# A change to a kernel

A Trainium2 kernel in raw Bass. Each change is traced through the code before it is run; then its result is given, and at the end why.

## The kernel

This version passes the check below. Parts that the changes do not touch are left out, as marked.

~~~python
from contextlib import ExitStack
import concourse.bass as bass
from concourse import mybir
ALU = mybir.AluOpType
ACT = mybir.ActivationFunctionType
AX = mybir.AxisListType
F32 = mybir.dt.float32
F32R = mybir.dt.float32r
BF16 = mybir.dt.bfloat16
F16 = mybir.dt.float16
I32 = mybir.dt.int32
U32 = mybir.dt.uint32
U8 = mybir.dt.uint8
P = 128
TOP = 2
# ... lines 16 to 18 left out
RING = 4
class Steps:
    def __init__(self, eng, sem, per_tile=0):
        self.eng, self.sem, self.per_tile, self.base, self.n = eng, sem, per_tile, 0, 0
    def tile(self, i):
        assert self.n in (0, self.per_tile), (self.n, self.per_tile)
        self.base, self.n = i * self.per_tile, 0
    def done(self, ins):
        self.n += 1
        ins.then_inc(self.sem, 1)
        self.eng.wait_ge(self.sem, self.base + self.n)
def gnn_program(nc, A, out):
    x, src, dst = A["x"], A["src"], A["dst"]
    N, F = x.shape
    E = src.shape[0]
    T = (N + P - 1) // P
    NP = T * P
    LAST = N - (T - 1) * P
    EC = (E + P - 1) // P
    EG = (EC + P - 1) // P
    HC = A["L1_gnn_W_conv"].shape[1]
    HL = A["L1_gnn_W_lin"].shape[1]
    NE, _, H = A["L3_gnn_w1"].shape
# ... lines 42 to 44 left out
    BANK = 512
    NB = (NP + BANK - 1) // BANK
    TPB = BANK // P
    FIELDS, BITS = 6, 3
    FW = 528
    UNROLL = 4
# ... lines 51 to 65 stand in the diff
    a_rev = nc.dram_tensor("counts_dst_on_rows", (T, P, T * P), F32, kind="Internal").ap()
    a_fwd2 = nc.dram_tensor("rests_src_on_rows", (T, P, T * P), F32, kind="Internal").ap()
    a_rev2 = nc.dram_tensor("rests_dst_on_rows", (T, P, T * P), F32, kind="Internal").ap()
    xbuf = nc.dram_tensor("expert_rows_in", (TRASH + TOP * NP, F), F32, kind="Internal").ap()
    ybuf = nc.dram_tensor("expert_rows_out", (YCH * P, F), F32, kind="Internal").ap()
    with ExitStack() as ctx:
        def sb(name, shape, dt=F32):
            return ctx.enter_context(nc.sbuf_tensor(name, shape, dt))
        sems = {}
        def S(name):
            if name not in sems:
                sems[name] = ctx.enter_context(nc.semaphore(name))
            return sems[name]
        X = sb("X", [P, T, F])
        blk = [sb(f"blk{n}", [P, T * P], F32R) for n in range(2)]
# ... lines 81 to 104 left out
        ndst = sb("ndst", [P, T])
        dis = sb("dis", [P, T])
# ... lines 107 to 113 stand in the diff
        G2 = sb("G2", [P, F])
        V = sb("V", [P, F])
# ... lines 116 to 140 left out
        def view(buf, at, n, dt):
            w = 2 if dt in (F32, I32, U32) else 1
            v = buf[:, at:at + n * w]
            return (v if dt == BF16 else v.bitcast(dt)), at + n * w
# ... lines 145 to 151 stand in the diff
        band_rows = [rg(f"band_rows{n}", [P, NP], F32R) for n in range(2)]
        band_cols = [blk[1], rblk]
        outdeg_by = rg("outdeg_by", [P, T, T])
        at = 0
        iota_f, at = view(xsb, at, FW, F16)
        iota_p, at = view(xsb, at, P, F16)
        src_rows_i, at = view(xsb, at, EG * P, I32)
        dst_rows_i, at = view(xsb, at, EG * P, I32)
        src_rows, at = view(xsb, at, EG * P, F32)
        dst_rows, at = view(xsb, at, EG * P, F32)
        chunk_lo, at = view(xsb, at, EG * 32, F32)
        chunk_hi, at = view(xsb, at, EG * 32, F32)
        chunk_id, at = view(xsb, at, EG * P, F32)
        in_band, at = view(xsb, at, EG * P, F32)
# ... lines 166 to 185 stand in the diff
        one_s = one_s.rearrange("p (b s) -> p b s", b=UNROLL)
        one_d, at = view(xsa, at, UNROLL * P, BF16)
        one_d = one_d.rearrange("p (b s) -> p b s", b=UNROLL)
        assert at <= UNROLL * (FW + 2 + P)
# ... lines 190 to 192 left out
        XSb = xsb_scope.enter_context(nc.sbuf_tensor("xsb", [P, T, PARTS, F], F32R))
# ... lines 194 to 198 left out
        mw = over.enter_context(nc.sbuf_tensor("expert_weights", [P, T * PARTS * F * 2], BF16))
        over.close()
        def cut(buf, at, shape, dt=F32):
# ... lines 202 to 208 left out
        at = 0
        top_val, at = cut(mx, at, (T, TOP))
        top_idx, at = cut(mx, at, (T, TOP), U32)
        idxf, at = cut(mx, at, (T, TOP))
        gap, at = cut(mx, at, (T,))
        OH1, at = cut(mx, at, (T, NE))
        chosen, at = cut(mx, at, (T, NE), BF16)
        before_tile, at = cut(mx, at, (T + 1, NE), BF16)
        rk, at = cut(mx, at, (TOP, T))
        slot, at = cut(mx, at, (TOP, T))
        keep, at = cut(mx, at, (TOP, T))
        ecnt, at = cut(mx, at, (NE,))
        eint, at = cut(mx, at, (NE,), I32)
        eincl, at = cut(mx, at, (NE,))
        ebase, at = cut(mx, at, (NE,))
        ecol, at = cut(mx, at, (2,))
        assert at <= 10240
        w1s, w2s, xin, xTs, hTs, yout, b2s, ring = ([] for _ in range(8))
        for base, lot, room in ((mw, ((w1s, (KF, H), RING), (w2s, (HT, F), RING)), T * PARTS * F * 2),
                                (mx, ((xin, (F,), RING), (yout, (F,), RING), (b2s, (F,), RING), (xTs, (F,), 2),
                                      (hTs, (HT, P), 2)), 10240)):
# ... lines 230 to 239 left out
        for n in range(4):
            v, _ = cut(mw, 2 * n * TOP * F, (TOP, F))
            ring.append(v)
        at = 8 * TOP * F
        SQ, at = cut(mw, at, (T, F))
        out_stats, at = cut(mw, at, (T, 6))
        out_mv, at = cut(mw, at, (T, 2))
        out_r, at = cut(mw, at, (T,))
        bn_r, at = cut(mw, at, (KF,))
        assert at <= T * PARTS * F * 2
        psum = ctx.enter_context(nc.psum_tensor("psum", [P, 8, BANK], F32))
# ... lines 251 to 257 left out
        def digit(n):
            return digits[:, n % 2, :].bitcast(U8).rearrange("p (c b) -> p c b", b=4)[:, :, n // 2]
        def of_field(v, n):
            return v[:, n * FW:(n + 1) * FW]
# ... lines 262 to 267 stand in the diff
        SIGNALS = {
            "scaled": ["l0", "h2b"], "part0": ["split", "l0", "l1", "h1a", "h1b", "h2a", "h2b"],
            "summed": ["l0", "l1", "h1a", "h1b", "h2a", "h2b", "l3"],
            "g_turned": ["l0", "l1", "h1b", "l3"], "pre": ["l0", "l1", "l3"], "x_turned": ["l0", "l1", "l3"],
# ... lines 272 to 275 left out
        SIGNALS["part1"] = SIGNALS["part0"]
        SIGNALS["sum_read"] = SIGNALS["low"] = SIGNALS["summed"]
        SIGNALS["gT"], SIGNALS["xT"] = SIGNALS["g_turned"], SIGNALS["x_turned"]
# ... lines 279 to 286 stand in the diff
            pass
        def tiles(e, body):
            pipeline(e, [(0, body)])
        def pipeline(e, stages, whole=None):
            depth = max(lag for lag, _ in stages)
            def turn(it, par, known):
                todo = [(lambda f=f, lag=lag: f(it(lag), (par + lag) % 2)) for lag, f in stages
                        if not known or 0 <= it(lag) < T]
                if whole is None:
                    for f in todo:
                        f()
                else:
                    whole(it, par, todo, known)
            pairs = (T - depth) // 2
            for n in range(depth):
                turn(lambda lag, n=n: n - lag, n % 2, True)
            with e.Fori(0, pairs) as j:
                for u in range(2):
                    turn(lambda lag, u=u: 2 * j + (depth + u - lag), (depth + u) % 2, False)
            for n in range(depth + 2 * pairs, T + depth):
                turn(lambda lag, n=n: n - lag, n % 2, True)
        def sync_moe(e):
            def expert_of(c):
                return e.value_load(etab[0:1, bass.ds(c, 1)], min_val=0, max_val=NE - 1)
            def load_rows(c, n):
                e.dma_start(xin[n], xbuf[bass.ds(c * P, P), :]).then_inc(S(f"rows_in{n}"), 16)
# ... lines 313 to 316 left out
                e.dma_start(w2s[n], A["L3_gnn_w2"][bass.ds(ex, 1), :, :].rearrange("a (k p) f -> p (a k) f", p=P))\
                    .then_inc(S(f"w2_in{n}"), 16)
# ... lines 319 to 325 stand in the diff
                load_w1(ex, c)
# ... lines 327 to 346 left out
            carry_wait(e)
# ... lines 348 to 350 left out
            for g in range(T // SPLIT):
                e.wait_ge(S("out_made"), (g + 1) * SPLIT)
                lo, hi = g * SPLIT, min((g + 1) * SPLIT, T - 1)
# ... lines 354 to 358 left out
        def pe_moe(e):
            for h in range(HT):
                mm = e.transpose(psum[:, 5, h * NE:(h + 1) * NE], b1rows[:, h * P:(h + 1) * P], identF[0:NE, 0:NE])
# ... lines 362 to 364 left out
            for q in range(-(-T // tpb)):
                lo, hi = q * tpb, min(T, (q + 1) * tpb)
# ... lines 367 to 615 left out
        def _(e):
# ... lines 617 to 630 left out
            e.sem_inc(S("edges_loaded"), 1)
# ... lines 632 to 648 left out
            load(col["a"][:, :], A["L2_gnn_a"].rearrange("(p a) -> p a", a=1).to_broadcast([P, 1]))
            def zero_rows(buf, c, n):
# ... lines 651 to 663 stand in the diff
            def store_cols(i, par):
                e.wait_ge(S("band_turned"), TURNS * (i + 1) + 1)
                e.dma_start(a_fwd[bass.ds(i, 1), :, :].rearrange("a p c -> p (a c)"), band_cols[par][:, :].bitcast(F32))\
                    .then_inc(S(f"cols_stored_{par}"), 16)
            pipeline(e, [(1, store_rows), (2, store_cols)])
# ... lines 669 to 675 stand in the diff
            with e.If(is_heavy > 0):
                with e.Fori(0, T) as b:
# ... lines 678 to 683 left out
                            .then_inc(S("rest_stored"), 16)
# ... lines 685 to 717 stand in the diff
            phase_end(e, "load")
            e.wait_ge(S("rows_float"), 2)
            e.wait_ge(S("ident_set"), 1)
            for g in range(EG):
                e.transpose(psum[:, 0, g * P:(g + 1) * P], src_rows[:, g * P:(g + 1) * P], identF[:, :])
                mm = e.transpose(psum[:, 1, g * P:(g + 1) * P], dst_rows[:, g * P:(g + 1) * P], identF[:, :])
            mm.then_inc(S("edges_turned"), 1)
            e.wait_ge(S("chunk_ends"), 2)
            for g in range(EG):
                e.matmul(psum[0:32, 2, g * P:(g + 1) * P], chunk_lo[:, g * 32:(g + 1) * 32], identF[:, :],
                         start=True, stop=True)
                mm = e.matmul(psum[0:32, 3, g * P:(g + 1) * P], chunk_hi[:, g * 32:(g + 1) * 32], identF[:, :],
                              start=True, stop=True)
            mm.then_inc(S("chunk_rows"), 1)
            e.wait_ge(S("band_cols_ready"), 2)
            for k in range(2):
# ... lines 734 to 743 stand in the diff
                        for q in range(2)]
                for o, lo, hi in cuts:
                    e.matmul(o, zrow[:, 0:P], zrow[:, 0:hi - lo], start=True, stop=True)
                def groups(lo, hi):
                    with e.Fori(lo, hi) as g:
                        for u in range(UNROLL):
                            if u == 0:
                                e.wait_ge(S("targets_ready"), g + 1)
                            e.wait_ge(S("sources_ready"), UNROLL * g + u + 1)
                            for o, lo, hi in cuts:
                                mm = e.matmul(o, one_d[:, u, :], one_s[:, u, lo:hi], start=False, stop=True,
                                              skip_group_check=True)
                            mm.then_inc(S("onehots_used"), 1)
                groups(before, middle)
                if side:
                    side()
                groups(middle, upto)
                e.matmul(psum[:, 2 * par + 1, BANK - 1:BANK], zrow[:, 0:P], zrow[:, 0:1], start=True, stop=True)\
                    .then_inc(S("band_summed"), 1)
# ... lines 763 to 769 stand in the diff
                        for k, t in enumerate(tiles_):
                            o = k % 3 * TURNED
                            mm = e.matmul(psum[:, s + k // 3, o:o + TURNED], band_rows[par][:, t * P:(t + 1) * P],
                                          identR[:, :], start=True, stop=True)
                        mm.then_inc(S("band_transposed"), 1)
                return do
# ... lines 776 to 789 stand in the diff
            phase_end(e, "checked")
# ... lines 791 to 798 stand in the diff
                        w = min(BANK, NP - q * BANK)
                        e.matmul(psum[:, q, 0:w], zrow[:, 0:P], zrow[:, 0:w], start=True, stop=True)
                    with e.Fori(UNROLL * before, UNROLL * upto) as k:
                        e.wait_ge(S("wide_ready"), (FIELDS + 1) * (k + 1))
                        for q in range(NB):
                            w = min(BANK, FIELDS * FW - q * BANK)
                            mm = e.matmul(psum[:, q, 0:w], one_d[:, 0, :], wide_s[:, q * BANK:q * BANK + w],
                                          start=False, stop=True, skip_group_check=True)
                        mm.then_inc(S("wide_used"), 1)
# ... lines 808 to 810 left out
                    for n in range(2):
                        for r in range(ROUNDS):
                            e.wait_ge(S("rest_turned"), 2 * ROUNDS * b + ROUNDS * n + r)
                            for t in range(r * ROUND, min(T, (r + 1) * ROUND)):
# ... lines 815 to 818 left out
                                mm = e.matmul(psum[:, 0, o:o + TURNED], v, identR[:, :], start=True, stop=True)
                            mm.then_inc(S("rest_transposed"), 1)
            phase_end(e, "rests")
# ... lines 822 to 828 stand in the diff
                        e.wait_ge(S("tile_sum_read"), past(ph, "sum_read") + i - 1)
# ... lines 830 to 837 stand in the diff
                                carry_wait(e)
                                for k2 in range(T):
                                    rest = e.matmul(o, rblk[:, k2 * P:(k2 + 1) * P], XS[:, k2, :, 0:Fw],
# ... lines 841 to 844 left out
                    if own:
                        mm = e.matmul(o, identR[:, 0:P],
                                      XS[:, bass.ds(i, 1), :, 0:Fw].rearrange("p a s f -> p (a s) f"),
                                      start=False, stop=True)
                    mm.then_inc(S("tile_summed"), 1)
# ... lines 850 to 857 left out
            def turn(ph, need, sig, o, a, nt):
                def step(i, par):
                    e.wait_ge(S("tile_" + need), past(ph, need) + i + 1)
                    v = a[par] if isinstance(a, list) else a
                    for k in range(nt):
                        mm = e.transpose(o[:, k * P:(k + 1) * P], v[:, k * P:(k + 1) * P], identF[:, :])
                    mm.then_inc(S("tile_" + sig), 1)
                return step
            def dense(ph, need, sig, o, pairs):
                def step(i, par):
# ... lines 868 to 874 left out
                    for n_, (l, r) in enumerate(pairs):
                        mm = e.matmul(v, l, r, start=(n_ == 0), stop=(n_ == len(pairs) - 1))
# ... lines 877 to 906 left out
        def _(e):
# ... lines 908 to 910 left out
            def read_words(b, par):
                e.wait_ge(S("band_summed"), b + 1)
                if not (isinstance(b, int) and b < 2):
                    e.wait_ge(S("digits_cut"), 2 * (b - 1))
# ... lines 915 to 917 left out
            def out_rounds(lo, hi):
                def do(b, par):
                    if lo == 0:
                        e.wait_ge(S(f"cols_stored_{par}"), 8 * (b - par))
                    for r in range(lo, hi):
                        e.wait_ge(S("band_transposed"), TURNS * b + r + 1)
                        s, tiles_ = turned_tiles(par, r)
                        n, banks = min(len(tiles_), 3), -(-len(tiles_) // 3)
                        turned = psum[:, s:s + banks, 0:n * TURNED].rearrange("p g (t c) -> p g t c", c=TURNED)
                        e.activation(outdeg_by[:, bass.ds(b, 1), r * TURN:r * TURN + n * banks]
                                     .rearrange("p a (g t) -> p (a g) t", t=n), turned[:, :, :, P], ACT.Copy)
                        e.activation(band_cols[par][:, r * TURN * P:(r * TURN + n * banks) * P]
# ... lines 930 to 936 stand in the diff
            with e.If(is_heavy > 0):
                with e.Fori(0, T) as b:
                    e.wait_ge(S("rest_stored"), 64 * b)
                    e.wait_ge(S("wide_summed"), b + 1)
                    e.activation(band_rows[0][:, :], psf[:, 0:NP], ACT.Copy).then_inc(S("plane0_made"), 1)
                    for n in range(2):
                        for r in range(ROUNDS):
                            w = min(T, (r + 1) * ROUND) - r * ROUND
                            e.wait_ge(S("rest_transposed"), 2 * ROUNDS * b + ROUNDS * n + r + 1)
                            e.activation(band_cols[n][:, r * ROUND * P:(r * ROUND + w) * P]
                                         .rearrange("p (t c) -> p t c", c=P),
                                         psum[:, 0, 0:w * TURNED].rearrange("p (t c) -> p t c", c=TURNED)[:, :, 0:P],
                                         ACT.Copy).then_inc(S("rest_turned"), 1)
                    e.activation(outdeg_by[:, bass.ds(b, 1), :].rearrange("p a t -> p (a t)"),
                                 psum[:, 7, 0:2 * T].rearrange("p (t two) -> p t two", two=2)[:, :, 0],
                                 ACT.Copy).then_inc(S("rest_degrees"), 1)
# ... lines 953 to 955 left out
            def split_a(ph, need, a, XS, w):
                def do(i, par):
                    e.wait_ge(S("tile_" + need), past(ph, need) + i + 1)
                    e.activation(XS[:, bass.ds(i, 1), 0, 0:w].rearrange("p a f -> p (a f)"), pick(a, par), ACT.Copy)\
                        .then_inc(S("tile_part0"), 1)
                return do
            def low(ph, w, scale):
                def do(i, par):
                    e.wait_ge(S("tile_summed"), past(ph, "summed") + i + 1)
                    e.wait_ge(S("tile_sum_read"), past(ph, "sum_read") + i)
                    e.activation(Lo[:, 0:w], agg[par][:, w:2 * w], ACT.Copy, scale=scale[:, bass.ds(i, 1)])\
                        .then_inc(S("tile_low"), 1)
                return 1, do
            def copy(ph, need, sig, o, a, func=ACT.Copy, **kw):
                def do(i, par):
                    e.wait_ge(S("tile_" + need), past(ph, need) + i + 1)
                    e.activation(o, pick(a, par), func, **kw).then_inc(S("tile_" + sig), 1)
# ... lines 973 to 1002 left out
        def _(e):
# ... lines 1004 to 1024 left out
            ends = scr1[:, 0:2 * EG]
# ... lines 1026 to 1028 left out
            e.tensor_copy(chunk_lo.rearrange("p (g b) -> p g b", g=EG),
                          ends[:, 0:EG].unsqueeze(2).to_broadcast([P, EG, 32])).then_inc(S("chunk_ends"), 1)
            e.tensor_copy(chunk_hi.rearrange("p (g b) -> p g b", g=EG),
                          ends[:, EG:2 * EG].unsqueeze(2).to_broadcast([P, EG, 32])).then_inc(S("chunk_ends"), 1)
# ... lines 1033 to 1039 left out
            st.done(e.scalar_tensor_tensor(scol, fcol, float(-FW), srccol, ALU.mult, ALU.add))
            st.done(e.tensor_scalar(icol, icol, 1, None, ALU.bitwise_and))
            st.done(e.scalar_tensor_tensor(icol, fcol, 4.0, icol, ALU.mult, ALU.subtract))
# ... lines 1043 to 1048 stand in the diff
            B = slice(0, 32)
            st.done(e.tensor_scalar(in_band[B, :], psum[B, 2, :], bandcol[B, 3:4], None, ALU.is_le))
# ... lines 1051 to 1064 left out
            br = bandrow[0:1, :]
            st.done(e.tensor_copy(br[:, 0:64], psum[0:1, 4, 0:64]))
            st.done(e.tensor_tensor(scr1[0:1, 0:32], br[:, 32:64], br[:, 0:32], ALU.subtract))
            groups = words[0][0:1, 0:32]
            st.done(e.tensor_scalar(groups, scr1[0:1, 0:32], float(UNROLL - 1), None, ALU.add))
# ... lines 1070 to 1134 stand in the diff
                st.done(e.tensor_reduce(outdeg[:, :], outdeg_by[:, :, :].rearrange("p b t -> p t b"), AX.X, ALU.add))
            sum_outdeg()
            st.done(e.tensor_reduce(totals[:, 0:1], outdeg[:, :], AX.X, ALU.add))
            st.done(e.tensor_reduce(totals[:, 1:2], indeg[:, :], AX.X, ALU.add))
            e.sem_inc(S("degrees_summed"), 1)
            e.wait_ge(S("edges_summed"), 1)
            st.done(e.tensor_copy(totals[:, :], psum[:, 0, 0:2]))
            st.done(e.tensor_tensor(heavy[0:1, 0:1], totals[0:1, 0:1], totals[0:1, 1:2], ALU.is_lt))
            phase_end(e, "checked")
# ... lines 1144 to 1150 stand in the diff
                    e.wait_ge(S("plane1_made"), b + 1)
            phase_end(e, "rests")
# ... lines 1153 to 1158 left out
            e.sem_inc(S("degrees_read"), 1)
# ... lines 1160 to 1165 left out
            def split_v(ph, a, XS, w, i):
                e.wait_ge(S("tile_part0"), past(ph, "part0") + i + 1)
                e.tensor_tensor(XS[:, bass.ds(i, 1), 1, 0:w].rearrange("p a f -> p (a f)"), a,
                                XS[:, bass.ds(i, 1), 0, 0:w].rearrange("p a f -> p (a f)").bitcast(F32),
                                ALU.subtract).then_inc(S("tile_part1"), 1)
            def read_sum(ph, i, par, w, scale, o=None):
                e.wait_ge(S("tile_low"), past(ph, "low") + i + 1)
                e.scalar_tensor_tensor((G if o is None else o)[:, 0:w], agg[par][:, 0:w], tcol(scale, i), Lo[:, 0:w],
                                       ALU.mult, ALU.add).then_inc(S("tile_sum_read"), 1)
# ... lines 1175 to 1203 left out
                st0.done(e.tensor_tensor(V[:, :], pD[par], bc["l0"][:, :], ALU.add))
# ... lines 1205 to 1264 left out
            def l3_x4(i, par):
                e.wait_ge(S("tile_pre"), past("l3", "pre") + i + 1)
                e.wait_ge(S("tile_x4_kept"), past("l3", "x4_kept") + i)
                e.tensor_tensor(V[:, :], pD[0], bc["gc"][:, :], ALU.add).then_inc(S("tile_x4_made"), 1)
            def l3_top(i, par):
                st4.tile(i)
                e.wait_ge(S("tile_logits"), past("l3", "logits") + i + 1)
                st4.done(e.tensor_tensor(U[:, 0:NE], pD2[par][:, 0:NE], bgb[:, :], ALU.add))
                carry_wait(e)
                st4.done(e.max(max8[:, :], U[:, 0:NE]))
                carry_wait(e)
# ... lines 1276 to 1278 left out
                e.wait_ge(S("tile_top"), past("l3", "top") + i + 1)
# ... lines 1280 to 1282 left out
        def _(e):
            e.memset(identF[:, :], 0.0).then_inc(S("pool_cleared"), 1)
            e.wait_ge(S("pool_cleared"), 1)
            e.affine_select(out=identF[:, :], in_=identF[:, :], compare_op=ALU.not_equal, fill=1.0, base=0,
                            pattern=[[-1, P]], channel_multiplier=1).then_inc(S("ident_set"), 1)
            e.iota(iota_f, [[1, FW]], base=0, channel_multiplier=0, allow_small_or_imprecise_dtypes=True)\
                .then_inc(S("iotas_set"), 1)
            e.iota(iota_p, [[1, P]], base=0, channel_multiplier=0, allow_small_or_imprecise_dtypes=True)\
                .then_inc(S("iotas_set"), 1)
            e.iota(chunk_id, [[1, EG * P]], base=0, channel_multiplier=0, allow_small_or_imprecise_dtypes=True)\
# ... lines 1293 to 1299 stand in the diff
            e.memset(valid[:, :], 1.0).then_inc(S("masks_set"), 1)
            e.wait_ge(S("masks_set"), 3)
            e.affine_select(out=triB[:, :], in_=triB[:, :], compare_op=ALU.is_gt, fill=0.0, base=0,
                            pattern=[[1, P]], channel_multiplier=-1).then_inc(S("masks_set"), 1)
            e.affine_select(out=vmask[:, :], in_=vmask[:, :], compare_op=ALU.is_ge, fill=0.0, base=LAST - 1,
                            pattern=[[0, P]], channel_multiplier=-1).then_inc(S("masks_set"), 1)
            e.affine_select(out=valid[:, :], in_=valid[:, :], compare_op=ALU.is_ge, fill=0.0, base=N - 1,
                            pattern=[[-P, T]], channel_multiplier=-1).then_inc(S("masks_set"), 1)
            e.iota(iota_e[:, :], [[1, NE]], base=0, channel_multiplier=0, allow_small_or_imprecise_dtypes=True)\
                .then_inc(S("masks_set"), 1)
            e.iota(trash[:, :, :], [[NP, TOP], [P, T]], base=TRASH, channel_multiplier=1,
                   allow_small_or_imprecise_dtypes=True).then_inc(S("masks_set"), 1)
# ... lines 1312 to 1314 left out
            e.wait_ge(S("masks_set"), 9)
            phase_end(e, "load")
# ... lines 1317 to 1329 stand in the diff
                e.tensor_copy(indeg[:, bass.ds(b, 1)], words[par][:, FW:FW + 1]).then_inc(S("degree_kept"), 1)
                if not (isinstance(b, int) and b < 2):
# ... lines 1332 to 1344 stand in the diff
            for n in (nsrc, ndst, dis):
# ... lines 1346 to 1349 left out
            def norm_tile(ph, lag):
                def body(i, par):
                    e.wait_ge(S("tile_moments"), past(ph, "moments") + i + 1)
                    carry_wait(e)
# ... lines 1354 to 1362 left out
            norm_tile("l0", 2)
            norm_tile("l1", 3)
# ... lines 1365 to 1367 left out
            norm_tile("h2b", 1)
            def l3_own(i, par):
                e.wait_ge(S("tile_x_turned"), past("l3", "x_turned") + i)
# ... lines 1371 to 1397 left out
~~~

## The check

Each version is built for the chip and then run in the instruction-level simulator with its race detector on. The run must end, and the outputs must be finite and agree with the reference within bounds. A version can fail by a data race, a semaphore race, a deadlock, NaN or inf, wrong values, a read of memory that it has not written, or a refusal by the build. The simulator fills memory that was never written with NaN and refuses most reads of bytes that still belong to an earlier tile. The race detector takes semaphore waits and drains, with what follows from them, as order. Queue order serves between TensorE's matmuls and transposes, except in the row-tile case below; on another engine it does not order a compute instruction's write after an earlier compute instruction's read, whatever the distance. It also counts as data races, when nothing orders them, two engines on one PSUM bank and 32-partition quadrant, reads included; two matmuls from different row tiles of one tiling mode into one bank and quadrant; and two Pool instructions in which different Q7 cores both read or both write the same 16 partitions, the cores being counted from each operand's start partition. A wait on an engine's compute instruction covers its earlier compute instructions. Most reads of SBUF or PSUM bytes last written under another tensor's name are refused, padding included.

## Change 1, to the kernel above

~~~diff
--- before.py
+++ after.py
@@ -51,15 +51,15 @@
     TURN = 6
     TURNS = -(-T // TURN)
     SPLIT = 5
+    CUT = (T + 1) // 2 * P
     ROUND = 3
     TURNED = P + 2
     ROUNDS = -(-T // ROUND)
     MAXCH = TOP * N // P + NE
     MAXCH = -(-MAXCH // RING) * RING
-    ZROWS = 12
-    NCH = -(-(MAXCH + RING) // ZROWS) * ZROWS
-    YROWS = -(-NCH // (3 * (T // 2 - 1)))
-    YCH = YROWS * 3 * (T // 2 - 1)
+    ZROWS = -(-(MAXCH + RING) // (T - 3))
+    NCH = MAXCH + RING
+    YCH = ZROWS * (T - 3)
     TRASH = NCH * P
     assert FIELDS * FW >= N and FW == 16 * 33 and T % 2 == 1 and T % SPLIT == 0 and NCH <= P and F == 256 and HC == P
     a_fwd = nc.dram_tensor("counts_src_on_rows", (T, P, T * P), F32, kind="Internal").ap()
@@ -107,7 +107,7 @@
         dinv = sb("dinv", [P, T])
         binv = sb("binv", [P, T])
         mhalf = sb("mhalf", [P, T])
-        tab = sb("tab", [1, 4, 32], I32)
+        tab = sb("tab", [1, 32], I32)
         heavy = sb("heavy", [1, 1], I32)
         totals = sb("totals", [P, 2])
         G = sb("G", [P, F])
@@ -145,7 +145,7 @@
         region = ExitStack()
         def rg(name, shape, dt=F32):
             return region.enter_context(nc.sbuf_tensor(name, shape, dt))
-        xsb = rg("counts_scratch", [P, 19200], BF16)
+        xsb = rg("counts_scratch", [P, 20480], BF16)
         xsa = rg("onehots", [P, UNROLL * (FW + 2 + P)], BF16)
         digits = rg("digits", [P, 2, FW], I32)
         wide_s = rg("wide_onehots", [P, FIELDS * FW], BF16)
@@ -166,20 +166,18 @@
         scr1, at = view(xsb, at, EG * P, F32)
         bandcol, at = view(xsb, at, 8, F32)
         bandrow, at = view(xsb, at, 5 * 32, F32)
-        band_at, at = view(xsb, at, 32, F32)
         dcol, at = view(xsb, at, EG * P, F32)
         scol, at = view(xsb, at, EG * P, F32)
         fcol, at = view(xsb, at, EG * P, F32)
         srccol, at = view(xsb, at, EG * P, F32)
         icol, at = view(xsb, at, EG * P, I32)
-        pairs_d = [None, None]
-        for n in range(2):
-            v, at = view(xsb, at, 2 * EG * P, F16)
-            pairs_d[n] = v.rearrange("p (c two) -> p c two", two=2)
+        v, at = view(xsb, at, 2 * EG * P, F16)
+        pairs_d = v.rearrange("p (c two) -> p c two", two=2)
+        nodes, at = view(xsb, at, NP, F16)
         words = [None, None]
         for n in range(2):
             words[n], at = view(xsb, at, FW + 2, I32)
-        assert at <= 19200
+        assert at <= 20480
         wcol = src_rows
         one_w = FW + 2
         one_s, at = view(xsa, 0, UNROLL * one_w, BF16)
@@ -262,6 +260,11 @@
         def turned_tiles(b_par, r):
             s = 4 + 2 * ((TURNS * b_par + r) % 2)
             return s, range(r * TURN, min(T, (r + 1) * TURN))
+        def groups_of(e, b):
+            v = e.value_load(tab[0:1, bass.ds(b, 1)], min_val=0, max_val=(1 << 30) - 1)
+            many = (v >> 9) & 127
+            before = e.snap(v >> 16)
+            return e.snap(v & 511), before, e.snap(before + (many >> 1)), e.snap(before + many)
         def phase_end(e, name):
             e.drain().then_inc(S("phases_ended"), 1)
             e.wait_ge(S("phases_ended"), 5 * (PHASES.index(name) + 1))
@@ -279,8 +282,11 @@
         SIGNALS["moments"] = SIGNALS["eps"] = SIGNALS["rstd"] = SIGNALS["x_kept"] = SIGNALS["normed"]
         def past(ph, name):
             return T * SIGNALS[name].index(ph)
-        def past_blocks(ph, par):
-            return (T // 2 + (1 - par)) * SIGNALS["summed"].index(ph)
+        def block_of(ph, par):
+            return (SIGNALS["summed"].index(ph) + par) % 2
+        def block_loads(ph, i, par):
+            return 8 * (past(ph, "summed") + i - block_of(ph, par)) + 16
+        HALVES = ((0, CUT), (CUT, NP))
         def carry_wait(e):
             e.sem_inc(S("waits_carried"), 1)
         def nothing(i, par):
@@ -319,7 +325,6 @@
             def load_b2(ex, n):
                 e.dma_start(b2s[n], A["L3_gnn_b2"][bass.ds(ex, 1), :].to_broadcast([P, F]))\
                     .then_inc(S(f"b2_in{n}"), 16)
-            e.wait_ge(S("rows_zeroed"), 16 * (NCH // ZROWS + YCH // YROWS))
             e.wait_ge(S("experts_known"), 1)
             for c in range(RING):
                 ex = expert_of(c)
@@ -651,13 +656,12 @@
                 e.dma_start(buf[bass.ds(c * P, n * P), :].rearrange("(p k) f -> p k f", p=P),
                             zrow[:, :].bitcast(F32).unsqueeze(1).to_broadcast([P, n, F]))\
                     .then_inc(S("rows_zeroed"), 16)
-            with e.Fori(0, NCH // ZROWS) as g:
-                zero_rows(xbuf, g * ZROWS, ZROWS)
             phase_end(e, "load")
             phase_end(e, "table")
             e.wait_ge(ld, n[0])
             def store_rows(i, par):
-                e.wait_ge(S("digits_cast"), FIELDS * (i + 1))
+                for half in ("lower_cast", "upper_cast"):
+                    e.wait_ge(S(half), FIELDS // 2 * (i + 1))
                 e.dma_start(a_rev[:, :, bass.ds(i * P, P)].rearrange("s p c -> p s c"),
                             band_rows[par][:, :].bitcast(F32).rearrange("p (s c) -> p s c", c=P))\
                     .then_inc(S(f"rows_stored_{par}"), 16)
@@ -669,7 +673,6 @@
             for par in range(2):
                 e.wait_ge(S(f"rows_stored_{par}"), 16 * (T // 2 + 1 - par))
                 e.wait_ge(S(f"cols_stored_{par}"), 16 * (T // 2 + 1 - par))
-            e.wait_ge(S("rows_zeroed"), 16 * (NCH // ZROWS))
             phase_end(e, "counts")
             phase_end(e, "checked")
             is_heavy = e.value_load(heavy[0:1, 0:1], min_val=0, max_val=1)
@@ -685,33 +688,44 @@
                 e.wait_ge(S("rest_stored"), 64 * T)
             phase_end(e, "rests")
             phase_end(e, "split")
-            def blocks(ph, mat, mat2):
-                def load_block(i, par):
-                    e.dma_start(blk[par][:, :].bitcast(F32), mat[bass.ds(i, 1), :, :].rearrange("a p c -> p (a c)"))\
-                        .then_inc(S(f"block_in{par}"), 16)
+            def blocks(ph, mat, mat2, after=None):
+                def load_half(ph, mat, i, par, h):
+                    n, (lo, hi) = block_of(ph, par), HALVES[h]
+                    e.dma_start(blk[n][:, lo:hi].bitcast(F32), mat[bass.ds(i, 1), :, lo:hi].rearrange("a p c -> p (a c)"))\
+                        .then_inc(S(f"block_in{n}{h}"), 16)
+                def load_rest(ph, mat2, i):
                     with e.If(is_heavy > 0):
                         e.wait_ge(S("rest_used"), past(ph, "summed") + i)
                         e.dma_start(rblk[:, :].bitcast(F32), mat2[bass.ds(i, 1), :, :].rearrange("a p c -> p (a c)"))\
                             .then_inc(S("rest_in"), 16)
-                load_block(0, 0)
-                load_block(1, 1)
+                def load_block(ph, mat, i, par, used=None):
+                    for h in range(2):
+                        if used is not None:
+                            e.wait_ge(S(("half_used", "tile_summed")[h]), used)
+                        load_half(ph, mat, i, par, h)
+                for i in range(2):
+                    if ph == "l0":
+                        load_block(ph, mat, i, i)
+                for i in range(2):
+                    load_rest(ph, mat2, i)
                 with e.Fori(1, T // 2) as j:
-                    if ph in ("h1a", "h2a", "h2b"):
-                        third = ("h1a", "h2a", "h2b").index(ph)
-                        zero_rows(ybuf, (third * (T // 2 - 1) + j - 1) * YROWS, YROWS)
                     for par in range(2):
-                        e.wait_ge(S("tile_summed"), past(ph, "summed") + 2 * j + par - 1)
-                        load_block(2 * j + par, par)
-                e.wait_ge(S("tile_summed"), past(ph, "summed") + T - 2)
-                load_block(T - 1, 0)
+                        if ph in ("l0", "l3"):
+                            zero_rows(xbuf if ph == "l0" else ybuf, (2 * j + par - 2) * ZROWS, ZROWS)
+                        load_block(ph, mat, 2 * j + par, par, past(ph, "summed") + 2 * j + par - 1)
+                        load_rest(ph, mat2, 2 * j + par)
+                load_block(ph, mat, T - 1, 0, past(ph, "summed") + T - 2)
+                load_rest(ph, mat2, T - 1)
+                if after is not None:
+                    for i in range(2):
+                        load_block(*after[:2], i, i, past(ph, "summed") + T - 1 + i)
                 phase_end(e, ph)
-            blocks("l0", a_fwd, a_fwd2)
-            blocks("l1", a_fwd, a_fwd2)
-            blocks("h1a", a_fwd, a_fwd2)
-            blocks("h1b", a_rev, a_rev2)
-            blocks("h2a", a_fwd, a_fwd2)
-            blocks("h2b", a_rev, a_rev2)
-            blocks("l3", a_fwd, a_fwd2)
+            turns_of = [("l0", a_fwd, a_fwd2), ("l1", a_fwd, a_fwd2), ("h1a", a_fwd, a_fwd2), ("h1b", a_rev, a_rev2),
+                        ("h2a", a_fwd, a_fwd2), ("h2b", a_rev, a_rev2), ("l3", a_fwd, a_fwd2), None]
+            for this, after in zip(turns_of, turns_of[1:]):
+                blocks(*this, after)
+            e.wait_ge(S("rows_zeroed"), 2 * 16 * (T - 3))
+            carry_wait(e)
             sync_moe(e)
         @block.tensor
         def _(e):
@@ -734,10 +748,8 @@
                 mm = e.transpose(psum[0:1, 4, k * 32:(k + 1) * 32], bandcol[0:32, k:k + 1], identF[0:32, 0:32])
             mm.then_inc(S("band_rows_up"), 1)
             phase_end(e, "table")
-            def chunks(b, par, side):
-                before = e.value_load(tab[0:1, 1, bass.ds(b, 1)], min_val=0, max_val=T * EC)
-                middle = e.value_load(tab[0:1, 3, bass.ds(b, 1)], min_val=0, max_val=T * EC)
-                upto = e.value_load(tab[0:1, 2, bass.ds(b, 1)], min_val=1, max_val=T * EC)
+            def chunks(b, par, ends, side):
+                _, before, middle, upto = ends
                 if not (isinstance(b, int) and b < 2):
                     e.wait_ge(S("words_read"), b - 1)
                 cuts = [(psum[:, 2 * par + q, 0:min(BANK, FW + 1 - q * BANK)], q * BANK, min(FW + 1, (q + 1) * BANK))
@@ -763,7 +775,8 @@
             def turn_rounds(lo, hi):
                 def do(b, par):
                     if lo == 0:
-                        e.wait_ge(S("digits_cast"), FIELDS * (b + 1))
+                        for half in ("lower_cast", "upper_cast"):
+                            e.wait_ge(S(half), FIELDS // 2 * (b + 1))
                     for r in range(lo, hi):
                         e.wait_ge(S("band_turned"), TURNS * b + r)
                         s, tiles_ = turned_tiles(par, r)
@@ -776,14 +789,18 @@
             def band(it, par, side, known):
                 if side:
                     side[0]()
-                if known and it(0) >= T:
+                ends = None if known and it(0) >= T else groups_of(e, it(0))
+                if side:
+                    side[1]()
+                if ends is None:
                     if side:
-                        side[1]()
+                        side[2]()
                 else:
-                    chunks(it(0), par, side[1] if side else None)
+                    chunks(it(0), par, ends, side[2] if side else None)
                 if side:
-                    side[2]()
-            pipeline(e, [(2, turn_rounds(0, 2)), (2, turn_rounds(2, 4)), (2, turn_rounds(4, TURNS))], band)
+                    side[3]()
+            pipeline(e, [(2, turn_rounds(0, 1)), (2, turn_rounds(1, 2)), (2, turn_rounds(2, 4)),
+                         (2, turn_rounds(4, TURNS))], band)
             phase_end(e, "counts")
             e.wait_ge(S("degrees_summed"), 1)
             e.matmul(psum[:, 0, 0:2], ones[:, :], totals[:, :], start=True, stop=True).then_inc(S("edges_summed"), 1)
@@ -791,8 +808,7 @@
             is_heavy = e.value_load(heavy[0:1, 0:1], min_val=0, max_val=1)
             with e.If(is_heavy > 0):
                 with e.Fori(0, T) as b:
-                    before = e.value_load(tab[0:1, 1, bass.ds(b, 1)], min_val=0, max_val=T * EC)
-                    upto = e.value_load(tab[0:1, 2, bass.ds(b, 1)], min_val=1, max_val=T * EC)
+                    _, before, _, upto = groups_of(e, b)
                     e.wait_ge(S("rest_turned"), 2 * ROUNDS * b)
                     e.wait_ge(S("rest_degrees"), b)
                     for q in range(NB):
@@ -822,7 +838,8 @@
             phase_end(e, "split")
             def aggregate(ph, XS, Fw, own, steps):
                 def add(i, par, side):
-                    e.wait_ge(S(f"block_in{par}"), 16 * past_blocks(ph, par) + 8 * (i - par) + 16)
+                    n = block_of(ph, par)
+                    e.wait_ge(S(f"block_in{n}0"), block_loads(ph, i, par))
                     if isinstance(i, int) and i < 2:
                         pass
                     else:
@@ -830,8 +847,12 @@
                     o = agg[par][:, 0:PARTS * Fw]
                     gap = min(8, (T - 1) // max(len(side), 1))
                     for k in range(T):
-                        mm = e.matmul(o, blk[par][:, k * P:(k + 1) * P], XS[:, k, :, 0:Fw],
+                        if k * P == CUT:
+                            e.wait_ge(S(f"block_in{n}1"), block_loads(ph, i, par))
+                        mm = e.matmul(o, blk[n][:, k * P:(k + 1) * P], XS[:, k, :, 0:Fw],
                                       start=(k == 0), stop=(k == T - 1 and not own))
+                        if (k + 1) * P == CUT:
+                            mm.then_inc(S("half_used"), 1)
                         if k == 0:
                             with e.If(is_heavy > 0):
                                 e.wait_ge(S("rest_in"), 16 * past(ph, "summed") + 16 * i + 16)
@@ -930,7 +951,16 @@
                                      .rearrange("p (g t c) -> p g t c", t=n, c=P), turned[:, :, :, 0:P], ACT.Copy)\
                             .then_inc(S("band_turned"), 1)
                 return do
-            pipeline(e, [(1, read_words), (2, out_rounds(0, TURNS)), (3, nothing)])
+            def cast_upper(b, par):
+                if not (isinstance(b, int) and b < 2):
+                    e.wait_ge(S("band_transposed"), TURNS * (b - 1))
+                e.wait_ge(S(f"rows_stored_{par}"), 8 * (b - par))
+                e.wait_ge(S("digits_cut"), 2 * b + 2)
+                for n in (1, 3, 5):
+                    e.activation(of_field(band_rows[par], n), digit(n), ACT.Copy, scale=0.5 ** BITS)\
+                        .then_inc(S("upper_cast"), 1)
+            pipeline(e, [(1, read_words), (2, out_rounds(0, 2)), (2, out_rounds(2, 4)), (1, cast_upper),
+                         (2, out_rounds(4, TURNS)), (3, nothing)])
             phase_end(e, "counts")
             phase_end(e, "checked")
             is_heavy = e.value_load(heavy[0:1, 0:1], min_val=0, max_val=1)
@@ -1043,6 +1073,7 @@
             st.done(e.tensor_scalar(icol, icol, 127.0, None, ALU.add))
             st.done(e.tensor_scalar(wcol.bitcast(I32), icol, 23, None, ALU.arith_shift_left))
             st.done(e.tensor_copy(dcol, psum[:, 1, 0:EG * P]))
+            st.done(e.tensor_scalar(pairs_d, dcol.unsqueeze(2).to_broadcast([P, EG * P, 2]), float(-(NP // 2)), None, ALU.add))
             e.wait_ge(S("chunk_rows"), 1)
             e.wait_ge(S("iotas_set"), 5)
             e.wait_ge(S("chunk_ends"), 2)
@@ -1070,65 +1101,59 @@
             st.done(e.tensor_scalar(groups, groups, UNROLL.bit_length() - 1, None, ALU.arith_shift_right))
             st.done(e.tensor_scalar(groups, groups, 2.0, None, ALU.max))
             st.done(e.tensor_copy(scr1[0:1, 0:32], groups))
-            st.done(e.memset(br[:, 128:160], 1.0))
-            st.done(e.tensor_tensor_scan(br[:, 64:96], br[:, 128:160], scr1[0:1, 0:32], 0.0, ALU.mult, ALU.add))
+            st.done(e.memset(br[:, 96:128], 1.0))
+            st.done(e.tensor_tensor_scan(br[:, 64:96], br[:, 96:128], scr1[0:1, 0:32], 0.0, ALU.mult, ALU.add))
             st.done(e.tensor_tensor(br[:, 32:64], br[:, 64:96], scr1[0:1, 0:32], ALU.subtract))
-            st.done(e.tensor_scalar(groups, groups, 1, None, ALU.arith_shift_right))
-            st.done(e.tensor_copy(scr1[0:1, 0:32], groups))
-            st.done(e.tensor_tensor(br[:, 96:128], br[:, 32:64], scr1[0:1, 0:32], ALU.add))
             st.done(e.memset(one_s[:, :, FW:FW + 1], 1.0))
-            st.done(e.tensor_copy(tab[:, :, :].rearrange("a k b -> a (k b)"), br[:, 0:128]))
+            st.done(e.scalar_tensor_tensor(br[:, 0:32], scr1[0:1, 0:32], 512.0, br[:, 0:32], ALU.mult, ALU.add))
+            st.done(e.tensor_copy(groups, br[:, 32:64]))
+            st.done(e.tensor_scalar(groups, groups, 16, None, ALU.arith_shift_left))
+            st.done(e.tensor_copy(tab[:, :], br[:, 0:32]))
+            st.done(e.tensor_tensor(tab[:, :], tab[:, :], groups, ALU.bitwise_or))
             phase_end(e, "table")
-            def chunk_loop(b, many, lo, hi):
-                first = e.value_load(tab[0:1, 0, bass.ds(b, 1)], min_val=0, max_val=EC - 1)
-                before = e.value_load(tab[0:1, 1, bass.ds(b, 1)], min_val=0, max_val=T * EC)
-                ends = {n: e.value_load(tab[0:1, n, bass.ds(b, 1)], min_val=(n == 2), max_val=T * EC)
-                        for n in (lo, hi) if n != 1}
-                ends[1] = before
+            def chunk_loop(b, many, ends, lo, hi):
+                first, before = ends[0], ends[1]
                 with e.Fori(ends[lo], ends[hi]) as g:
                     def chunk(u):
                         return nc.s_assert_within(first + UNROLL * (g - before) + u, 0, EC + 2 * UNROLL - 2,
                                                   skip_runtime_bounds_check_because="g runs from before to upto")
                     many(b, g, chunk)
-                return ends[hi]
             lanes = [P, UNROLL, P // 2, 2]
-            def packed(targets):
-                def do(b, g, chunk):
-                    for u in range(UNROLL):
-                        c = chunk(u)
-                        e.wait_ge(S("onehots_used"), UNROLL * g + u + 1)
-                        e.tensor_scalar(one_s[:, u, 0:FW], iota_f, scol[:, bass.ds(c, 1)], wcol[:, bass.ds(c, 1)],
-                                        ALU.is_equal, ALU.mult).then_inc(S("sources_ready"), 1)
-                        if u == 0:
-                            e.wait_ge(S("onehots_used"), UNROLL * g + UNROLL)
-                            e.tensor_tensor(one_d[:, :, :].rearrange("p u (d two) -> p u d two", two=2),
-                                            iota_p.rearrange("p (d two) -> p d two", two=2).unsqueeze(1)
-                                            .to_broadcast(lanes),
-                                            targets[:, bass.ds(c, UNROLL), :].unsqueeze(2).to_broadcast(lanes),
-                                            ALU.is_equal).then_inc(S("targets_ready"), 1)
-                return do
+            def packed(b, g, chunk):
+                for u in range(UNROLL):
+                    c = chunk(u)
+                    e.wait_ge(S("onehots_used"), UNROLL * g + u + 1)
+                    e.tensor_scalar(one_s[:, u, 0:FW], iota_f, scol[:, bass.ds(c, 1)], wcol[:, bass.ds(c, 1)],
+                                    ALU.is_equal, ALU.mult).then_inc(S("sources_ready"), 1)
+                    if u == 0:
+                        e.wait_ge(S("onehots_used"), UNROLL * g + UNROLL)
+                        e.tensor_tensor(one_d[:, :, :].rearrange("p u (d two) -> p u d two", two=2),
+                                        nodes[:, bass.ds(b * P, P)].rearrange("p (d two) -> p d two", two=2).unsqueeze(1)
+                                        .to_broadcast(lanes),
+                                        pairs_d[:, bass.ds(c, UNROLL), :].unsqueeze(2).to_broadcast(lanes),
+                                        ALU.is_equal).then_inc(S("targets_ready"), 1)
             def wide(b, g, chunk):
                 for u in range(UNROLL):
                     c = chunk(u)
                     e.wait_ge(S("wide_used"), UNROLL * g + u)
-                    e.tensor_scalar(one_d[:, 0, :], iota_p, band_at[:, bass.ds(b, 1)], dcol[:, bass.ds(c, 1)],
+                    e.tensor_scalar(one_d[:, 0, :], nodes[:, bass.ds(b * P, P)], float(NP // 2), dcol[:, bass.ds(c, 1)],
                                     ALU.add, ALU.is_equal).then_inc(S("wide_ready"), 1)
                     for n in range(FIELDS):
                         e.tensor_scalar(of_field(wide_s, n), iota_f, float(n * FW), srccol[:, bass.ds(c, 1)],
                                         ALU.add, ALU.is_equal).then_inc(S("wide_ready"), 1)
+            ends = [None]
             def first_half(b, par):
-                e.wait_ge(S("targets_made"), b + 1)
-                chunk_loop(b, packed(pairs_d[par]), 1, 3)
+                ends[0] = groups_of(e, b)
+                chunk_loop(b, packed, ends[0], 1, 2)
             def cut(b, par):
                 e.wait_ge(S("words_read"), b + 1)
                 if not (isinstance(b, int) and b < 1):
-                    e.wait_ge(S("digits_cast"), FIELDS * b)
+                    for half in ("lower_cast", "upper_cast"):
+                        e.wait_ge(S(half), FIELDS // 2 * b)
                 for n, mask in enumerate((0x070707, 0x383838)):
                     e.tensor_scalar(digits[:, n, :], words[par][:, 0:FW], mask, None, ALU.bitwise_and)                        .then_inc(S("digits_cut"), 1)
             def second_half(b, par):
-                done = chunk_loop(b, packed(pairs_d[par]), 3, 2)
-                e.wait_ge(S("targets_ready"), done)
-                e.sem_inc(S("band_built"), 1)
+                chunk_loop(b, packed, ends[0], 2, 3)
             pipeline(e, [(0, first_half), (1, cut), (0, second_half), (2, nothing)])
             phase_end(e, "counts")
             def sum_outdeg():
@@ -1144,7 +1169,7 @@
             is_heavy = e.value_load(heavy[0:1, 0:1], min_val=0, max_val=1)
             with e.If(is_heavy > 0):
                 with e.Fori(0, T) as b:
-                    chunk_loop(b, wide, 1, 2)
+                    chunk_loop(b, wide, groups_of(e, b), 1, 3)
                     e.wait_ge(S("plane0_made"), b + 1)
                     e.tensor_tensor(band_rows[1][:, :], psum[:, :, :].rearrange("p b c -> p (b c)")[:, 0:NP],
                                     band_rows[0][:, :].bitcast(F32), ALU.subtract).then_inc(S("plane1_made"), 1)
@@ -1293,7 +1318,7 @@
                 .then_inc(S("iotas_set"), 1)
             e.iota(bandcol[:, 2:4], [[P - 1, 2]], base=0, channel_multiplier=P,
                    allow_small_or_imprecise_dtypes=True).then_inc(S("iotas_set"), 1)
-            e.iota(band_at, [[P, 32]], base=0, channel_multiplier=0, allow_small_or_imprecise_dtypes=True)\
+            e.iota(nodes, [[1, NP]], base=-(NP // 2), channel_multiplier=0, allow_small_or_imprecise_dtypes=True)\
                 .then_inc(S("iotas_set"), 1)
             for m in (triB, vmask):
                 e.memset(m[:, :], 1.0).then_inc(S("masks_set"), 1)
@@ -1317,13 +1342,6 @@
             phase_end(e, "table")
             e.sem_inc(S("onehots_used"), UNROLL)
             e.sem_inc(S("band_turned"), 1)
-            def targets(b, par):
-                if not (isinstance(b, int) and b < 2):
-                    e.wait_ge(S("band_built"), b - 1)
-                    carry_wait(e)
-                both = [P, EG * P, 2]
-                e.tensor_tensor(pairs_d[par], dcol.unsqueeze(2).to_broadcast(both),
-                                band_at[:, bass.ds(b, 1)].unsqueeze(2).to_broadcast(both), ALU.subtract)                    .then_inc(S("targets_made"), 1)
             def cast(b, par):
                 e.wait_ge(S("words_read"), b + 1)
                 carry_wait(e)
@@ -1332,13 +1350,11 @@
                     e.wait_ge(S("band_transposed"), TURNS * (b - 1))
                 e.wait_ge(S(f"rows_stored_{par}"), 8 * (b - par))
                 carry_wait(e)
-                for n in (0, 2, 4, 1, 3, 5):
-                    if n < 2:
-                        e.wait_ge(S("digits_cut"), 2 * b + 1 + n)
-                        carry_wait(e)
-                    o = of_field(band_rows[par], n)
-                    (e.tensor_scalar(o, digit(n), 0.5 ** BITS, None, ALU.mult) if n % 2 else e.tensor_copy(o, digit(n)))                        .then_inc(S("digits_cast"), 1)
-            pipeline(e, [(0, targets), (2, cast), (4, nothing)])
+                e.wait_ge(S("digits_cut"), 2 * b + 1)
+                carry_wait(e)
+                for n in (0, 2, 4):
+                    e.tensor_copy(of_field(band_rows[par], n), digit(n)).then_inc(S("lower_cast"), 1)
+            pipeline(e, [(1, cast), (3, nothing)])
             phase_end(e, "counts")
             phase_end(e, "checked")
             phase_end(e, "rests")
~~~

### Trace

1. Hunks in diff order.
 - Constants: CUT is added; ZROWS, NCH and YCH are redefined.
 - `tab` goes from [1,4,32] to [1,32].
 - counts_scratch goes from 19200 to 20480; `band_at` is dropped, `pairs_d` becomes single, `nodes` (NP, F16) is new.
 - `groups_of` unpacks one word.
 - `block_of`, `block_loads` and HALVES replace `past_blocks`.
 - Sync: the early rows_zeroed waits and the xbuf zero loop go; `store_rows` waits on two cast semaphores; `blocks` loads halves, prefetches the next phase, and zeroes xbuf in l0 and ybuf in l3.
 - PE: packed ends, four side stages, half waits, `half_used`.
 - ACT: `cast_upper` is new. DVE: packing, static targets, no band_built. Pool: `targets` goes; `cast` keeps fields 0, 2, 4.

2. Sizes. `turn_rounds(4, TURNS)`, T odd, T%5==0 and FIELDS*FW=3168>=N fit T=25: TURNS=5, NP=3200, CUT=13*128=1664. N, NE and E are not printed. Scratch in 2-byte units, old: 656+16+320+64+2120=3176, plus 29*EG*128. At EG=4 that is 18024, under 19200. New: 656+16+320+3200+2120=6312, plus 27*512=13824, gives 20136, under 20480. The tensor grows by 2560 bytes per partition; the full SBUF total cannot be formed from the printed lines.

3. Is the packed word exact? `br[:, 0:32]` becomes groups*512+first in fp32, below 2^16 while groups<128 and first<512, so exact. `groups` receives `before`, is shifted by 16 and OR-ed into `tab`; the shift and the OR are integer operations on int32. `groups_of` takes `v & 511`, `(v >> 9) & 127` and `v >> 16`. Middle is before+(many>>1), which equals the old column. An EC of 391 in one band would give 98 groups, inside seven bits. The ones moved to `br[:, 96:128]` are written before the scan. Each of these passes through `st.done`, so same-engine reads are waited. Closed.

4. Do the targets still match? `nodes` holds -1600..1599 and `pairs_d` holds dcol-1600, both exact in fp16 for every dst below NP. The band slice `nodes[:, bass.ds(b * P, P)]` equals pairs_d exactly where dst is in band b. The heavy path adds 1600 back and compares with dcol. Pool's `nodes` iota increments iotas_set, DVE has `e.wait_ge(S("iotas_set"), 5)`, and the load and table phases follow. `pairs_d` never changes now, so removing band_built and targets_made leaves no WAR on it.

5. Can the split cast race? Pool reads `digits[:,0]` after digits_cut 2b+1; ACT reads `digits[:,1]` after 2b+2. They write disjoint fields of `band_rows[par]`. Before reuse both wait for TURNS*(b-1) transposes and 8*(b-par) stores: for b=2 these are 5 and 16, which is band 0 finished. `cut` for band b waits 3b on each cast, so band b-1 has left `digits`. Each semaphore has one incrementing engine, and PE and `store_rows` wait on both. Ordered.

6. Could `cast_upper` close a cycle? At turn t ACT does read_words(t-1), rounds 0..3 of t-2, cast_upper(t-1), then round 4. The cast needs DVE's `cut(t-1)`, which follows first_half(t). That half needs PE's first chunks of t, which follow PE rounds 0 and 1; their turned-bank waits reach only earlier rounds. Rounds 2 and 3 are PE's middle side work, needing nothing from second_half(t). The second half follows `cut`, whose cast wait concerns t-2, done at turn t-1. PE round 4 needs ACT rounds through 2, before the cast. First trips drop absent bands, and the last turn (t=26) has no chunks and no cast. No cycle.

7. Half blocks. For l0, buffer 0 gets tile 0 and `block_loads` is 16; tile 2 gives 24-8=... recomputed: 8*(0+2-0)+16=32. For l1 tile 0 the index is 1, so block_of is 1, and 8*(25-1)+16=208, the 13th load of buffer 1 (tiles 1,3,..,23 are twelve). Agrees. The reload of tile 2 waits half_used 1 and tile_summed 1, tile 0's values. PE increments half_used on k=12 and waits for the second half at k=13. The prefetch of the next tile 0 waits past+24, the finish of tile 23, and that of tile 1 waits past+25. At the end of l3 `after` is None. WAR and RAW are both covered. Under is_heavy, rest 1 waits rest_used past+1, which tile 0 gives after rest 0, so no cycle forms.

8. Zero fills. With (MAXCH+RING)=60, say, ZROWS is 3 and 22 fills cover 66 chunks. xbuf has TRASH+6400 rows, so the overrun past 60 chunks lands in trash rows, in bounds. ybuf has YCH=66 chunks exactly. Total increments are 22 per buffer, 2*16*22=704, matching `e.wait_ge(S("rows_zeroed"), 2 * 16 * (T - 3))`.

9. Who orders the xbuf zeros before the expert rows are scattered there? Before, Sync had `e.wait_ge(S("rows_zeroed"), 16 * (NCH // ZROWS))` directly before `phase_end(e, "counts")`, so every engine past counts had the zeros behind it. Now the fills issue in l0, the counts wait is gone, and the sole printed rows_zeroed wait stands after `phase_end(e, "l3")`, on Sync only. `phase_end` is a drain plus a barrier; Sync's drain covers the engine, not the landing of Sync's DMAs in flight. The Trainium skill's page on DMA says that nothing orders one DMA after another but the first one's completion semaphore, the same queue included.

10. Could something else carry it? The block loads' semaphores are other DMAs' completions. The skill says the increment is a strongly ordered write, so on silicon a later full-width load implies the older fills landed. Whether the check credits that is open, and no wait before l3's end names rows_zeroed. `carry_wait` increments waits_carried, on which no printed line waits. sync_moe's own xbuf reads follow the wait. The scatter by index belongs to GpSimd, and those lines are left out, so a wait there cannot be excluded. If there were one, the removed counts wait would have had no evident purpose.

11. Weighing. Packing, casts, half blocks and space close on printed lines. The open place is the xbuf zero write against the row scatter: its earlier barrier was deleted and the replacement waits on another engine, after the end of l3. A data race on DRAM is the likeliest failure. It depends on unprinted scatter lines and on whether later completions on the queue are credited, so the forecast is held with moderate confidence.

Verdict before the run: it fails with a data race (chance of passing: 43 in 100).

### Result

The version passed the check. It also gave the right result on a Trainium2 chip.

## Why change 1 passed

A near version deadlocked:

~~~text
DeadlockException: Deadlock detected!
simulate(): machine quiescent with 6 timeline(s) still parked — deadlock:
  Core 0: PE waits for DVE, DVE waits for PE.
  The program has branches, so an instruction said to be still to come may never run.
  Core 0: PE is stuck at I-9933 (FusedRegOps, just before kernel.py:766): targets_ready (Sem152) is 0 and must be >= 82. DVE I-6046 (TensorTensor, kernel.py:1128) would add 1, but comes 6 instructions after I-6024, where DVE is stuck; 9 more instructions would add to it.
[cut]
~~~

From that version to this one:

~~~diff
--- before.py
+++ after.py
@@ -1103,4 +1103,6 @@
             st.done(e.tensor_copy(scr1[0:1, 0:32], groups))
             st.done(e.memset(br[:, 96:128], 1.0))
+            st.done(e.tensor_tensor_scan(br[:, 64:96], br[:, 96:128], scr1[0:1, 0:32], 0.0, ALU.mult, ALU.add))
+            st.done(e.tensor_tensor(br[:, 32:64], br[:, 64:96], scr1[0:1, 0:32], ALU.subtract))
             st.done(e.memset(one_s[:, :, FW:FW + 1], 1.0))
             st.done(e.scalar_tensor_tensor(br[:, 0:32], scr1[0:1, 0:32], 512.0, br[:, 0:32], ALU.mult, ALU.add))
~~~

Each band's `before` must be the running total of the groups in earlier bands. PE and DVE count semaphores by that absolute group number: PE waits `targets_ready` for `g + 1`, and DVE waits `onehots_used` for `UNROLL * g + u + 1`. Pool starts that count with `e.sem_inc(S("onehots_used"), UNROLL)`, so the first g must be 0.

In the passing version the `tensor_tensor_scan` line forms the inclusive sums, and `br[:, 64:96]` minus `scr1[0:1, 0:32]` puts the exclusive sums in `br[:, 32:64]`. Band 0 therefore starts at 0. Then `st.done(e.tensor_copy(groups, br[:, 32:64]))` takes them to `groups`, which is shifted by 16 and OR-ed into `tab`.

The near version lacks both lines. `br[:, 32:64]` then still holds what `st.done(e.tensor_copy(br[:, 0:64], psum[0:1, 4, 0:64]))` put there, a per-band chunk end. The message reports `targets_ready` at 0 with 82 needed, so PE's first g was 81. With the same start, DVE would need `onehots_used` at 4*81+1 = 325 while only 4 were given. That is likely the wait at I-6024, which the message does not name. PE cannot raise the count before DVE's first one-hots, so each waits for the other. The rule comes from the code; the message confirms the cycle.

The trace in hindsight. Steps 10 and 11 went wrong; what step 9 reads from the printed lines holds. They made the moved `rows_zeroed` wait into a likely DRAM race, although the conflicting scatter is not printed, so no racing pair could be named. The sentence that an unseen wait would leave the old one "no evident purpose" was a guess, used as evidence. Step 10's "no wait before l3's end names rows_zeroed" was read from the printed lines alone. Step 11 also counts space as closed on printed lines, although step 2 assumed EG and could not form the SBUF total. The printed code showed that Sync waits for all fills before `sync_moe(e)`, and that in l0 each fill is issued on Sync ahead of half-block loads whose full counts PE waits for; the question should have stayed open. The passing run reports no such race. The scatter itself is not printed.

Step 3 came closest to the near version's fault but stopped at "written before the scan". It checked widths and field exactness, and never evaluated `before` for band 0 against `targets_ready` and `onehots_used`. The printed scan, subtraction and `g + 1` wait would have shown that the first value must be 0. The recounted sums in steps 2 and 7 hold, given the assumed EG of 4.

To carry over. When a change repacks a table of loop bounds that also serve as semaphore counts, evaluate the first band's start and confirm that, starting from the initial semaphore values, the first waits of the engines can be met without each waiting for the other.
